# A change to a kernel

A Trainium2 kernel in Tile. Each change is traced through the code before it is run; then its result is given, and at the end why.

## The inputs

From the reference program:

~~~python
kernel_name = 'mk_decoder_preln_d1_seqx_r4_4b78f9'
~~~

The reference program's inputs, by name, type and shape:

~~~text
x: float32 [4, 512, 512]
ctx_1024: float32 [4, 512, 256]
L0_attn_w_qkv: float32 [1536, 512]
L0_attn_w_out: float32 [512, 512]
L0_attn_b_out: float32 [512]
L0_xattn_Wq: float32 [128, 256]
L0_xattn_bq: float32 [128]
L0_xattn_Wk: float32 [128, 256]
L0_xattn_bk: float32 [128]
L0_ffn_Wg: float32 [8, 512, 512]
L0_ffn_Wu: float32 [8, 512, 512]
L0_ffn_Wd: float32 [8, 512, 512]
L0_ffn_Ga: float32 [2, 512, 64]
L0_ffn_Gb: float32 [2, 64, 512]
L0_ffn_Ua: float32 [2, 512, 64]
L0_ffn_Ub: float32 [2, 64, 512]
L0_ffn_Da: float32 [2, 512, 64]
L0_ffn_Db: float32 [2, 64, 512]
L0_ffn_Wr: float32 [512, 8]
L0_ffn_temperature: float32 [1]
~~~

## The kernel

This version passes the check below. Parts that the changes do not touch are left out, as marked.

~~~python
import math
from contextlib import ExitStack
import concourse.bass as bass
import concourse.tile as tile
from concourse import mybir
from concourse.bass import ds, ts
from concourse.masks import make_identity
from concourse._compat import with_exitstack
F32 = mybir.dt.float32
F32R = mybir.dt.float32r
F16 = mybir.dt.float16
BF16 = mybir.dt.bfloat16
# ... lines 13 to 16 left out
AX = mybir.AxisListType
PSUM = bass.MemoryType.PSUM
DRAM = bass.MemoryType.DRAM
XN_ACT = True
MAX_DEBT = 2000.0
LEAD = 14
X_FIRST = True
LOAD = 6
# ... lines 25 to 35 stand in the diff
PAIRS_AT = {0: 4, 2: 0, 4: 6}
PLAN_AT = 3
LOAD_AT = 8
WORK_AT = 12
GATHERS = 3
P = 128
# ... lines 42 to 45 left out
VT = 2 * TILES
TABLE = {
    "upto": P,
# ... lines 49 to 57 left out
EPS = 1e-5
# ... lines 59 to 62 left out
def tile_decoder_layer(
    ctx: ExitStack,
# ... lines 65 to 83 left out
    Wr: bass.AP,
    temperature: bass.AP,
    tables_in: bass.AP,
    out: bass.AP,
):
    nc = tc.nc
    B, S, D = x.shape
    C = ctxT.shape[1]
    E = Wg.shape[0]
    NL, R, _ = GaT.shape
    NT = S // P
    ND = D // P
    NC = C // P
    NB = S // P
    HD = 32
    H = D // HD
    HG = P // HD
    VW = 2 * HD + 1
    SCALE = 1.0 / math.sqrt(HD)
    const = ctx.enter_context(tc.tile_pool(name="const", bufs=1))
    dram = ctx.enter_context(tc.tile_pool(name="dram", bufs=1, space=DRAM))
    xin = x.rearrange("b (i p) d -> b p i d", p=P)
    xout = out.rearrange("b (i p) d -> b p i d", p=P)
    rows_d = dram.tile([B * S, D + E], F32, name="rows_d")
    aT_d = [dram.tile([P, 2, NT, S], F32R, name=f"aT_d{b}") for b in range(B)]
# ... lines 109 to 115 stand in the diff
        nc.vector.tensor_tensor(dst, src, hi.bitcast(F32), ALU.subtract)
    clock = [0.0]
    def spend(moving):
        n = math.prod(moving.shape[1:])
        least = 25.0 if mybir.dt.size(moving.dtype) == 2 else 107.0
        passes = 2 if moving.dtype == F32 else 1
        clock[0] += passes * max(least, n / 2.4)
    def matmul(pm, stationary, moving, start, stop):
        nc.tensor.matmul(pm, stationary, moving, start=start, stop=stop)
        spend(moving)
    def transpose(pt, src, unit):
        nc.tensor.transpose(pt, src, unit)
        clock[0] += 54.0 * (1 if src.dtype == F32R else 2)
    def pause(ns):
        yield clock[0] + ns
    def mm3(pm, stat, mov, chunks):
        for c in chunks:
            sh, sl = stat(c)
            mh, ml = mov(c)
            matmul(pm, sh, mh, start=(c == chunks[0]), stop=False)
            matmul(pm, sh, ml, start=False, stop=False)
            matmul(pm, sl, mh, start=False, stop=(c == chunks[-1]))
            if c != chunks[-1]:
                yield MID
    def run(steps):
        for _ in steps:
            pass
    ident = const.tile([P, P], F32, name="ident")
    make_identity(nc, ident)
    identr = const.tile([P, P], F32R, name="identr")
    nc.vector.tensor_copy(identr, ident)
    mhalf = const.tile([P, 1], F32, name="mhalf")
    nc.gpsimd.memset(mhalf, -0.5)
    before = const.tile([P, E, E], F32, name="before")
    nc.gpsimd.memset(before, 0.0)
# ... lines 151 to 169 stand in the diff
    tiles = tails.enter_context(tc.tile_pool(name="tiles", bufs=4, side="right"))
    wo = tails.enter_context(tc.tile_pool(name="wo", bufs=4, side="right"))
    work = tails.enter_context(tc.tile_pool(name="work", bufs=3, side="right"))
    stat = tails.enter_context(tc.tile_pool(name="stat", bufs=4, side="right"))
    rt = tails.enter_context(tc.tile_pool(name="rt", bufs=1, side="right"))
    ps_m = tails.enter_context(tc.tile_pool(name="ps_m", bufs=2, space=PSUM, side="right"))
    def pm_tile(name):
        return ps_m.tile([P, 512], F32, tag="pm", name=f"pm_{name}")
    def pair(name, pool):
# ... lines 179 to 207 stand in the diff
        split_lo(lo, pt, hi)
    def transposed_tile(src, name):
        t = tiles.tile([P, 2, ND, P], F32R, tag="tile", name=name)
        transposed(src, t[:, 0], t[:, 1], name)
        return t
    def idle(count):
        for _ in range(count):
            yield None
    def router(b, logits):
        def new(shape, name):
            return rt.tile([P, *shape], F32, tag=name, name=f"{name}_{b}")
        def per_token(a):
            return a.unsqueeze(2).to_broadcast([P, NT, E])
        inh = new([NT, E], "inh")
        nc.vector.tensor_scalar(inh, logits, itemp, -80.0, ALU.mult, ALU.max)
        nc.scalar.activation(inh, inh, AF.Exp, scale=-1.0)
        nc.vector.tensor_scalar(inh, inh, 1.0, None, ALU.add)
        nc.vector.reciprocal(inh, inh)
        zone = new([NT, E], "zone")
        nc.vector.tensor_scalar(zone, inh, GOLDEN_LOWER, None, ALU.is_ge)
        nc.vector.scalar_tensor_tensor(zone, inh, GOLDEN_UPPER, zone, ALU.is_le, ALU.mult)
        dist = new([NT, E], "dist")
        nc.vector.tensor_scalar(dist, inh, GOLDEN_CENTER, None, ALU.subtract)
        nc.vector.scalar_tensor_tensor(dist, dist, -1.0, dist, ALU.mult, ALU.max)
        wz = new([NT, E], "wz")
        nc.scalar.activation(wz, dist, AF.Exp, scale=-1.0 / 0.1)
        fb = new([NT, E], "fb")
        nc.scalar.activation(fb, dist, AF.Exp, scale=-1.0 / 0.3)
        nc.vector.tensor_tensor(wz, wz, zone, ALU.mult)
        none = new([NT], "none")
        nc.vector.tensor_reduce(none, wz, AX.X, ALU.add)
        nc.vector.tensor_scalar(none, none, 1e-8, None, ALU.is_lt)
        rival = fb.unsqueeze(2).to_broadcast([P, NT, E, E])
# ... lines 241 to 250 left out
        nc.vector.tensor_reduce(rank, better, AX.X, ALU.add)
        nc.vector.scalar_tensor_tensor(fb, rank, 1.5, fb, ALU.is_lt, ALU.mult)
        picked = new([NT, E], "picked")
        nc.vector.scalar_tensor_tensor(
            picked, rank, 1.5, per_token(none), ALU.is_lt, ALU.mult
        )
        nc.vector.tensor_tensor(
            chosen[:, :, ds(b * NT, NT)],
# ... lines 259 to 262 left out
        def normalise(w, name):
            total = new([NT], name)
            nc.vector.tensor_reduce(total, w, AX.X, ALU.add)
            nc.vector.tensor_scalar(total, total, 1e-8, None, ALU.max)
            nc.vector.reciprocal(total, total)
            nc.vector.tensor_tensor(w, w, per_token(total), ALU.mult)
        normalise(fb, "fbsum")
        nc.vector.tensor_tensor(fb, fb, per_token(none), ALU.mult)
        nc.vector.tensor_scalar(none, none, -1.0, 1.0, ALU.mult, ALU.add)
        nc.vector.tensor_tensor(wz, wz, per_token(none), ALU.mult)
        nc.vector.tensor_tensor(wz, wz, fb, ALU.add)
        normalise(wz, "wsum")
        dma(rows_d[ds(b * S, S), D : D + E].rearrange("(i p) e -> p i e", p=P), wz)
    current_tails = set()
    projected = set()
    def tail(b):
        shared = {"routed": 0}
        current_tails.update(range(NT))
        split = (range(ND),) if b < B - 1 else (range(ND - 1), range(ND - 1, ND))
# ... lines 282 to 288 stand in the diff
            for c in range(ND):
                dma(w[c], w_d[3 * ND + c])
            shared["w"] = w
            aT = pair(f"aTr_{b}", half)
            for k in range(2):
                dma(aT[k], aT_d[b][:, k])
            shared["aT"] = aT
            for i in range(NT):
                shared["o", i] = tiles.tile([P, 2, ND, P], F32R, tag="tile", name=f"oT_{b}_{i}")
        def turn(i, chunks):
            o, t = os_[b][:, i, :, :].rearrange("p h d -> p (h d)"), shared["o", i]
            hi, lo = (t[:, k, ds(chunks[0], len(chunks)), :] for k in range(2))
            transposed(o, hi, lo, f"o_{b}_{i}_{chunks[0]}", chunks)
        def product(i, t, mov, chunks, name):
            row = xr[b][:, i, :]
            pm = pm_tile(name)
            yield from mm3(pm, lambda c: (t[:, 0, c, :], t[:, 1, c, :]), mov, chunks)
            nc.vector.tensor_tensor(row, row, pm, ALU.add)
        def project(i, chunks):
            w, t = shared["w"], shared["o", i]
            yield from product(
                i, t, lambda c: (w[c][:, 0, :], w[c][:, 1, :]), chunks, f"po_{b}_{i}_{chunks[0]}"
            )
        def most():
            load()
            yield from pause(EVICTED)
            for i in range(NT):
                turn(i, split[0])
# ... lines 317 to 321 left out
        def begin():
            if len(split) == 1:
                load()
                yield from pause(EVICTED)
            for i in range(NT):
                turn(i, split[-1])
                shared[i] = True
                yield
        def chain(i):
            while i not in shared:
                yield clock[0] + 300.0
            aT = shared["aT"]
# ... lines 334 to 340 stand in the diff
            xn = norm(f"x_{b}_{i}")
            projected.add(i)
            yield
            yield from pause(NORMED)
            t = transposed_tile(xn, f"x_{b}_{i}")
            yield
            yield from pause(EVICTED)
# ... lines 348 to 350 left out
            dma(xout[b, :, i, :], row)
            xn = norm(f"f_{b}_{i}")
            dma(rows_d[ds((b * NT + i) * P, P), 0:D], xn)
            yield
            yield from pause(NORMED)
            pt = pm_tile(f"tf_{b}_{i}")
            for c in range(ND):
                transpose(pt[:, ts(c, P)], xn[:, ts(c, P)], ident)
            xt = work.tile([P, D], F32, tag="xt", name=f"xtf_{b}_{i}", bufs=2)
            nc.scalar.copy(xt, pt)
            yield
            yield from pause(EVICTED)
            pm = pm_tile(f"lg_{b}_{i}")
            for c in range(ND):
                matmul(
                    pm[:, 0:E],
                    xt[:, ts(c, P)],
                    wr_raw[:, c, :],
# ... lines 369 to 371 left out
            nc.scalar.copy(shared["logits"][:, i, :], pm[:, 0:E])
# ... lines 373 to 394 left out
    class Slots:
        def __init__(self, pool, psum, tb, name):
            self.pool, self.psum, self.tb, self.name = pool, psum, tb, name
        def new(self, shape, dtype, tag, bufs=1):
            self.number = getattr(self, "number", 0) + 1
            return self.pool.tile(
                [P, *shape], dtype, tag=tag, name=f"{tag}{self.name}_{self.number}", bufs=bufs
            )
        def counts(self):
# ... lines 404 to 440 left out
            upto = [new([P], F32, f"upto{w}") for w in range(2)]
# ... lines 442 to 447 left out
        def part(self, k0, n, first=None):
# ... lines 449 to 545 left out
        return ps_x.tile([P, 512], F32, tag="pt", name=name)
    def gather(idx, name, pool, rows=B * S):
# ... lines 548 to 563 left out
    def raw_weights(e, pool, low_pool, psum):
        raws = []
        for k, w in enumerate((Wg, Wu, Wd)):
            raw = pool.tile([P, ND, D], F32, tag="wraw", name=f"wraw{e}_{k}")
            dma(raw, w[e].rearrange("(c p) f -> p c f", p=P))
            if e < NL:
# ... lines 570 to 575 left out
                hi, lo = low("lhi", F32R), low("llo", F32R)
                split_hi(hi, both)
                split_lo(lo, both, hi)
                st = low_pool.tile([P, D], F32R, tag="lst", name=f"lst{e}_{k}", bufs=1)
# ... lines 580 to 591 left out
    def load_expert(e):
        pieces = {}
        raws = raw_weights(e, wraw, pools.get("low"), turned_tile)
        for k, f in [(k, f) for f in range(ND) for k in range(2)] + [(2, f) for f in range(ND)]:
            hi = wsp.tile([P, D], F32R, tag="w", name=f"wh{e}_{k}_{f}")
            lo = wsp.tile([P, D], F32R, tag="w", name=f"wl{e}_{k}_{f}")
            if k < 2:
                src = raws[k][:, :, ts(f, P)]
                hi3, lo3 = (t.rearrange("p (c f) -> p c f", c=ND) for t in (hi, lo))
            else:
                src, hi3, lo3 = raws[k][:, f, :], hi, lo
# ... lines 603 to 606 left out
    def rows_in(e, h):
# ... lines 608 to 612 left out
        scales = []
        for i, k in enumerate(parts[h]):
            g = gather(ident_of[:, e, k : k + 1], f"_{e}_{k}", pools[h], (B - 1 + h) * S)
            pt = turned_tile(f"xt_{e}_{k}")
# ... lines 617 to 619 left out
            hi, lo = (t[:, :, ts(i, P)] for t in xt)
# ... lines 621 to 627 left out
    def up(e, h, w):
# ... lines 629 to 631 left out
        for f in range(ND):
            pg = ps_g.tile([P, S], F32, tag="pg", name=f"pg_{e}_{h}_{f}")[:, 0:n]
            pu = ps_g.tile([P, S], F32, tag="pu", name=f"pu_{e}_{h}_{f}")[:, 0:n]
            for k, p in ((0, pg), (1, pu)):
                hi, lo = w[k, f]
# ... lines 637 to 646 left out
            hi, lo = (
# ... lines 648 to 653 left out
    def down(e, h, w):
        mid, scales = mids[e, h], taken[e, h][1]
# ... lines 656 to 666 left out
    class Jobs:
# ... lines 668 to 697 left out
        def plan(self, number, small, psum):
            lists, tb = self.lists, self.lists.tb
            names = iter(range(1000))
            def new(shape, dtype=F32):
                n = next(names)
                return small.tile([P, *shape], dtype, tag=f"job{n}", name=f"job{n}_{len(made)}")
# ... lines 704 to 725 left out
            step = new([VT])
# ... lines 727 to 766 left out
            row = new([ND], I32)
# ... lines 768 to 775 left out
            scale = new([1])
# ... lines 777 to 780 left out
        def load(self, ks, pool):
            row = self.state[2]
            for k in ks:
                w = (Wg, Wu, Wd)[k]
                raw = pool.tile([P, ND, D], F32, tag="wraw", name=f"job_w{k}_{len(made)}")
# ... lines 786 to 799 left out
        def work(self):
            new, psum, row, g, scale, idx = self.state
            def turned(src, name):
                pt = psum(f"job_{name}_{len(made)}")
# ... lines 804 to 826 left out
    def step():
# ... lines 828 to 831 left out
        while k < len(fill):
# ... lines 833 to 835 left out
            got = next(fill[k], fill)
# ... lines 837 to 841 left out
            else:
                if got is MID:
                    current.append(fill[k])
                return True
        return False
    def steps_while(condition):
        while condition():
            if not step():
                clock[0] += 100.0
    os_ = {}
    done = set()
    last_tail = []
    with ExitStack() as s1:
        att = s1.enter_context(tc.tile_pool(name="att", bufs=1))
        aw = s1.enter_context(tc.tile_pool(name="aw", bufs=2))
        ast = s1.enter_context(tc.tile_pool(name="ast", bufs=3))
        proj = s1.enter_context(ExitStack())
        xap = proj.enter_context(tc.tile_pool(name="xap", bufs=2))
        wp = proj.enter_context(tc.tile_pool(name="wp", bufs=4))
        ps_s = s1.enter_context(tc.tile_pool(name="ps_s", bufs=2, space=PSUM))
        ps_t = s1.enter_context(tc.tile_pool(name="ps_t", bufs=2, space=PSUM))
        ps_v = s1.enter_context(tc.tile_pool(name="ps_v", bufs=2, space=PSUM))
        RING = 4
        qst = [att.tile([P, 2, S], F32R, name=f"qst{n}") for n in range(RING)]
        kst = [att.tile([P, 2, S], F32R, name=f"kst{n}") for n in range(RING)]
        maxes = [att.tile([P, NT, 2, HD], F32R, name=f"maxes{n}") for n in range(2)]
        for n in range(2):
            nc.gpsimd.memset(maxes[n].bitcast(F32), 0.0)
        block = att.tile([2 * NB, NB], F32, name="block")
        nc.vector.tensor_tensor(
            block, ident[0 : 2 * NB, 0:NB], ident[0 : 2 * NB, NB : 2 * NB], ALU.add
# ... lines 873 to 879 stand in the diff
        xTa, scr, vm = {}, {}, {}
        def weight(b, n, tag="w"):
            w = wp.tile([P, 2, D], F32R, tag="w", name=f"w{n}_{b}")
            if b > 0:
                dma(w, w_d[n])
                return w
# ... lines 886 to 901 stand in the diff
                dma(raw, w_outT[ts(c, P), :])
                inv = scale["inv"][:, c : c + 1]
                nc.scalar.activation(hi, raw, AF.Copy, scale=inv)
                nc.vector.scalar_tensor_tensor(
                    lo, raw, inv, hi.bitcast(F32), ALU.mult, ALU.subtract
                )
            dma(w_d[n], w)
            return w
        scale = {}
        wv_raw = tiles.tile([P, ND, D], F32, tag="o", name="wv_raw", bufs=1)
        def value_scales():
# ... lines 913 to 923 stand in the diff
                    matmul(
                        sums[:, 2 * k : 2 * k + 2],
                        squares[c][:, ts(k, P)],
                        ones[:, 0:2],
                        start=(c == 0),
                        stop=(c == ND - 1),
                    )
            col = const.tile([P, ND], F32, name="col")
            nc.vector.tensor_scalar(
                col,
                sums[:, 0 : 2 * ND].rearrange("p (k t) -> p k t", t=2)[:, :, 0],
                1e-30,
                None,
                ALU.max,
            )
            nc.gpsimd.tensor_tensor(col, col, mhalf.to_broadcast([P, ND]), ALU.pow)
            nc.vector.tensor_scalar(col, col, 32768.0 / math.sqrt(D), None, ALU.mult)
            nc.vector.tensor_scalar(
                col.bitcast(I32), col.bitcast(I32), 0x7F800000, None, ALU.bitwise_and
            )
            inv = const.tile([P, ND], F32, name="inv")
            nc.vector.reciprocal(inv, col)
            scale["inv"] = inv
# ... lines 947 to 975 stand in the diff
                yield from mm3(pm, lambda c: (w[:, 0, c, :], w[:, 1, c, :]), rows(xTa[b]), range(ND))
# ... lines 977 to 986 stand in the diff
            b, q = pairs[n]
            heads = ds(q % 2 * 2, 2)
            for k, dst in ((0, qst[n % RING]), (1, kst[n % RING])):
                sc = scr[b, q // 2, k]
                for row, part in enumerate((0, 0, 1) if k == 0 else (0, 1, 0)):
                    dma(
                        dst[ds(row * HD, HD), :, :],
                        sc[heads, :, part, :].rearrange("h d n -> d h n"),
                    )
        def project_v(b):
            vm[b] = []
            w = [weight(b, 2 * ND + c) for c in range(ND)]
            for i in range(NB):
                v = att.tile([P, H, VW], F16, tag="vm", name=f"vm_{b}_{i}", bufs=VM_BUFS)
                vm[b].append(v)
                nc.gpsimd.memset(v[:, :, HD : HD + 1], 1.0)
                pm = pm_tile(f"v_{b}_{i}")
                yield from mm3(
                    pm,
                    lambda c: (xTa[b][0][:, c, ts(i, P)], xTa[b][1][:, c, ts(i, P)]),
                    lambda c: (w[c][:, 0, :], w[c][:, 1, :]),
                    range(ND),
                )
                v3 = pm.rearrange("p (h d) -> p h d", h=H)
                nc.scalar.copy(v[:, :, 0:HD], v3)
                nc.vector.tensor_tensor(v[:, :, HD + 1 : VW], v3, v[:, :, 0:HD], ALU.subtract)
                yield
            vm[b].append(None)
        exs = {}
        def score_units(n):
            q_, k_ = qst[n % RING], kst[n % RING]
            nm = ast.tile([P, NT, 2, NB], F32, tag="nm", name=f"nm_{n}")
            for h in range(2):
                for i in range(NT):
                    sp = ps_s.tile([P, S], F32, tag="s", name=f"s_{n}_{h}_{i}")
                    matmul(
                        sp,
                        q_[0 : 3 * HD, h, ts(i, P)],
                        k_[0 : 3 * HD, h, :],
# ... lines 1026 to 1028 left out
                    nc.vector.tensor_reduce(
                        nm[:, i, h, :],
                        sp.rearrange("p (j k) -> p j k", j=NB),
                        AX.X,
# ... lines 1033 to 1035 left out
                    if h == 1 and i == NT - 1:
                        mx = maxes[n % 2]
                        nc.vector.tensor_copy(mx[:, :, :, 0:NB], nm)
                        nc.vector.tensor_tensor(
                            mx[:, :, :, NB : 2 * NB],
                            nm,
                            mx[:, :, :, 0:NB].bitcast(F32),
                            ALU.subtract,
                        )
                        low = ast.tile([P, NT, 2], F32, tag="low", name=f"low_{n}")
                        nc.vector.tensor_reduce(low, nm, AX.X, ALU.min)
                        ex = ast.tile([P, NT, 2, NB], F32, tag="ex", name=f"ex_{n}")
                        nc.vector.tensor_tensor(
                            ex, low.unsqueeze(3).to_broadcast([P, NT, 2, NB]), nm, ALU.subtract
                        )
                        nc.scalar.activation(ex, ex, AF.Exp, scale=SCALE)
# ... lines 1052 to 1058 stand in the diff
                )
            for h in range(2):
                nc.scalar.copy(
                    q_[3 * HD : 3 * HD + 2 * NB, h, :], pt[ds(h * HD, 2 * NB), :].bitcast(F32)
                )
        def all_scores():
            late = None
            for n in range(len(pairs)):
                units = score_units(n)
                for u in range(UNITS):
                    next(units)
# ... lines 1070 to 1076 stand in the diff
            avs = {}
            def values(n, h, j, ph, pl, ow, bw):
                b, q = pairs[n]
                head = 2 * q + h
                if j % 2 == 0:
                    avs[0] = ps_v.tile(
                        [P, NT, 2, HD + 1], F32, tag="av", name=f"av_{n}_{h}_{j}"
                    )
                av = avs[0]
                v = vm[b][j][:, head, :]
                for i in range(NT):
                    o = av[:, i, j % 2, :]
                    matmul(o, ph[:, ts(i, P)], v[:, 0 : HD + 1], start=True, stop=False)
                    matmul(
                        o[:, 0:HD], ph[:, ts(i, P)], v[:, HD + 1 : VW], start=False, stop=False
                    )
                    matmul(o, pl[:, ts(i, P)], v[:, 0 : HD + 1], start=False, stop=True)
                if j % 2 == 0:
                    return
                js = ds(j - 1, 2)
                w = bw[:, :, h, js]
                nc.vector.tensor_tensor(w, exs[n][:, :, h, js], av[:, :, :, HD], ALU.mult)
                nc.vector.tensor_tensor(
                    ow[:, :, js, :],
                    av[:, :, :, 0:HD],
                    w.unsqueeze(3).to_broadcast([P, NT, 2, HD]),
# ... lines 1103 to 1113 stand in the diff
                    if h == 1:
                        rl = ast.tile([P, NT, 2], F32, tag="rl", name=f"rl_{n}")
                        nc.vector.tensor_reduce(rl, bw, AX.X, ALU.add)
                        nc.vector.reciprocal(rl, rl)
                        og = os_[b][:, :, ds(2 * q, 2), :]
                        nc.gpsimd.tensor_tensor(
                            og, og, rl.unsqueeze(3).to_broadcast([P, NT, 2, HD]), ALU.mult
                        )
            for n, (b, q) in enumerate(pairs):
                if q == 0:
                    os_[b] = tiles.tile([P, NT, H, HD], F32, tag="o", name=f"o_{b}", bufs=1)
                q_, k_ = qst[n % RING], kst[n % RING]
                bw = ast.tile([P, NT, 2, NB], F32, tag="bw", name=f"bw_{n}")
                for h in range(2):
                    ow = aw.tile([P, NT, NB, HD], F32, tag="ow", name=f"ow_{n}_{h}")
                    for j in range(NB):
                        if len(pend) > LAG:
                            values(*pend.pop(0))
                        st = ps_t.tile([P, S], F32, tag="st", name=f"st_{n}_{h}_{j}")
                        matmul(
                            st,
                            k_[0 : 3 * HD + 2 * NB, h, ts(j, P)],
                            q_[0 : 3 * HD + 2 * NB, h, :],
# ... lines 1137 to 1139 left out
                        p32 = aw.tile([P, S], F32, tag="p32", name=f"p32_{n}_{h}_{j}", bufs=3)
                        nc.scalar.activation(p32, st, AF.Exp, scale=SCALE)
                        ph = aw.tile([P, S], F16, tag="ph", name=f"ph_{n}_{h}_{j}", bufs=4)
                        nc.scalar.activation(ph, st, AF.Exp, scale=SCALE)
                        pl = aw.tile([P, S], F16, tag="pl", name=f"pl_{n}_{h}_{j}", bufs=4)
                        nc.gpsimd.tensor_tensor(pl, p32, ph, ALU.subtract)
# ... lines 1146 to 1150 left out
        def cross_projections():
            for k, src in enumerate((WqT, WkT)):
                raw = raw_tile(f"wx{k}_raw")[:, 0 : NC * P].rearrange("p (c d) -> p c d", c=NC)
# ... lines 1154 to 1156 left out
        def cross_weights(b):
            def hl_tile(name):
                return tiles.tile([P, 2, S], F32R, tag="tile", name=f"{name}_{b}")
            cT = [hl_tile(f"cT{c}") for c in range(NC)]
            for c in range(NC):
                raw = raw_tile(f"cr_{b}_{c}")
# ... lines 1163 to 1183 left out
            def turn(i):
                transposed(
                    ps[i], aT[0][:, :, ts(i, P)], aT[1][:, :, ts(i, P)], f"x_{b}_{i}"
                )
            for i in range(NT):
                pm = pm_tile(f"xs_{b}_{i}")
                yield from mm3(
                    pm,
                    lambda c: (qk[0][:, 0, ts(i, P)], qk[0][:, 1, ts(i, P)]),
# ... lines 1193 to 1195 left out
                nm = stat.tile([P, 1], F32, tag="xnm", name=f"xnm_{b}_{i}")
                nc.vector.tensor_reduce(nm, pm, AX.X, ALU.max, negate=True)
                ls = stat.tile([P, 1], F32, tag="xls", name=f"xls_{b}_{i}")
                p = raw_tile(f"xp_{b}_{i}")
                nc.scalar.activation(p, pm, AF.Exp, bias=nm, accum_out=ls)
                nc.vector.reciprocal(ls, ls)
                nc.vector.tensor_scalar(p, p, ls, None, ALU.mult)
                ps.append(p)
                yield
                if i > 0:
                    turn(i - 1)
                    yield
            yield from pause(EVICTED)
            turn(NT - 1)
            for w in range(2):
                dma(aT_d[b][:, w], aT[w])
            yield
        def project(b):
            yield from input_norm(b)
            for g in range(ND):
                yield from project_qk(b, g)
            yield from project_v(b)
# ... lines 1218 to 1232 stand in the diff
                while current_tails:
                    yield clock[0] + 300.0
                yield from cross_weights(b)
                crossed.add(b)
        def last():
            while current_tails or B - 1 not in crossed:
                yield clock[0] + 300.0
            most, rest = tail(B - 1)
            last_tail.extend(rest)
            yield from first_lists(lists)
            while len(done) < SPLIT_AFTER:
# ... lines 1244 to 1257 stand in the diff
                b = u // (H * NB)
                if u % (H * NB) == 0:
                    if b == 0:
                        fill.extend((rest(), cross_stream(CROSS[0])))
                    if b + 1 < B:
                        steps_while(lambda: len(vm.get(b, ())) <= NB)
                        fill.append(project(b + 1))
                if b > 0 and u % (H * NB) == LAG + 1:
                    steps_while(lambda: b - 1 not in crossed)
                    fill[0:0] = tail(b - 1)
                    fill.append(cross_stream(CROSS[b]))
                    if b == B - 1:
                        steps_while(lambda: len(vm.get(b, ())) <= NB)
                        proj.close()
                        lists = s1.enter_context(tc.tile_pool(name="lists", bufs=1))
# ... lines 1273 to 1287 stand in the diff
            run(scores)
            run(values)
            steps_while(lambda: fill)
    sl = ctx.enter_context(ExitStack())
    slp = sl.enter_context(tc.tile_pool(name="slp", bufs=1))
    s3 = ctx.enter_context(ExitStack())
    wraw = s3.enter_context(tc.tile_pool(name="wraw", bufs=2))
    wsp = s3.enter_context(tc.tile_pool(name="wsp", bufs=WSP))
    pools[0] = s3.enter_context(tc.tile_pool(name="ffn0", bufs=1))
# ... lines 1297 to 1299 left out
    second = Slots(slp, turned_tile, slot_tables(slp, "2"), "2")
    def early():
        while len(projected) < NT:
            yield clock[0] + 300.0
        yield from rows_in(order[0], 0)
# ... lines 1305 to 1311 stand in the diff
    tails.close()
    s2 = ctx.enter_context(ExitStack())
    pools[1] = s2.enter_context(tc.tile_pool(name="ffn1", bufs=1, side="right"))
    pools["job"] = s2.enter_context(tc.tile_pool(name="job", bufs=2, side="right"))
    pools["low"] = s2.enter_context(tc.tile_pool(name="low", bufs=1, side="right"))
    ps_o = s2.enter_context(tc.tile_pool(name="ps_o", bufs=2, space=PSUM, side="right"))
    run(second.counts())
    run(second.part(0, SECOND, held))
    run(second.experts(order[0], FIRST))
    number = slp.tile([P, 1], F32, name="number")
    assert JOBS == 1
    units = [(e, h) for e in order for h in range(2)]
    run(rows_in(*units[1]))
    for n, (e, h) in enumerate(units):
        if n > 0:
            run(up(e, h, w[e]))
# ... lines 1328 to 1333 left out
        if n == WORK_AT:
            jobs.load((2,), wraw)
            jobs.work()
        if n in PAIRS_AT:
            run(second.experts(PAIRS_AT[n], FIRST))
        if 0 < n and n + 1 < len(units):
            run(rows_in(*units[n + 1]))
        if n > 0:
            down(*units[n - 1], w[units[n - 1][0]])
        if h == 0 and n + 2 < len(units):
# ... lines 1344 to 1360 left out
_OUTS = [((4, 512, 512), "float32")]
# ... lines 1362 to 1377 left out
def kernel(**inputs):
# ... lines 1379 to 1412 left out
    for name, value in laid_out.items():
        a = _np.ascontiguousarray(value)
        arrays[f"in_{name}_dram"] = a
        args.append(
            nc.dram_tensor(
# ... lines 1418 to 1420 left out
    for i, (shape, dtype) in enumerate(_OUTS):
        dt = _mybir.dt.from_np(_np.dtype(dtype))
        args.append(nc.dram_tensor(f"out_{i}_dram", shape, dt, kind="ExternalOutput").ap())
# ... lines 1424 to 1426 left out
    got = tuple(r.results[0][f"out_{i}_dram"] for i in range(len(_OUTS)))
    return got[0]
~~~

## The check

Each version is built for the chip and then run in the instruction-level simulator with its race detector on. The run must end, and the outputs must be finite and agree with the reference within bounds. A version can fail by a data race, a semaphore race, a deadlock, NaN or inf, wrong values, a read of memory that it has not written, or a refusal by the build. The simulator fills memory that was never written with NaN and refuses most reads of bytes that still belong to an earlier tile. Tile gives a tile its slot at its first write; tiles of one tag take their slots in the order in which the code first writes them, while other ready work may be reordered; a deadlock over slots is found when the kernel is built.

## Change 1, to the kernel above

~~~diff
--- before.py
+++ after.py
@@ -25,11 +25,12 @@
 PITCH = (1900.0, 1900.0, 1900.0, 1700.0)
 LEAST_PITCH = 1300.0
 NORMED = 6000.0
-EVICTED = 2500.0
+EVICTED = 1500.0
 LAG = 3
 VM_BUFS = 8
 MID = "mid"
 WSP = 24
+WARM = 32
 SPLIT_AFTER = 6
 CROSS = ((0,), (1,), (2,), (3,))
 ORDER = [2, 3, 4, 0, 1, 5, 6, 7]
@@ -109,7 +110,7 @@
     w_d = [dram.tile([P, 2, D], F32R, name=f"w_d{n}") for n in range(4 * ND)]
     def dma(dst, src):
         dst, src = (t.bitcast(F32) if t.dtype == F32R else t for t in (dst, src))
-        nc.sync.dma_start(dst, src)
+        return nc.sync.dma_start(dst, src)
     def split_hi(dst, src):
         nc.scalar.copy(dst, src)
     def split_lo(dst, src, hi):
@@ -151,19 +152,21 @@
     for e in range(1, E):
         nc.gpsimd.memset(before[:, e, 0:e], 1.0)
     bq_sb = const.tile([P, 1], F32, name="bq_sb")
-    nc.gpsimd.dma_start(bq_sb, bq)
     bk_sb = const.tile([P, 1], F32, name="bk_sb")
-    nc.gpsimd.dma_start(bk_sb, bk)
     bo_sb = const.tile([P, D], F32, name="bo_sb")
-    nc.gpsimd.dma_start(bo_sb, b_out.to_broadcast([P, D]))
-    temp_sb = const.tile([P, 1], F32, name="temp_sb")
-    nc.gpsimd.dma_start(temp_sb, temperature.to_broadcast([P, 1]))
     wr_raw = const.tile([P, ND, E], F32, name="wr_raw")
-    nc.gpsimd.dma_start(wr_raw, Wr.rearrange("(c p) e -> p c e", p=P))
     itemp = const.tile([P, 1], F32, name="itemp")
-    nc.vector.reciprocal(itemp, temp_sb)
+    def constants():
+        dma(bq_sb, bq)
+        dma(bk_sb, bk)
+        dma(bo_sb, b_out.to_broadcast([P, D]))
+        dma(wr_raw, Wr.rearrange("(c p) e -> p c e", p=P))
+        dma(itemp, temperature.to_broadcast([P, 1]))
+        nc.vector.reciprocal(itemp, itemp)
     chosen = const.tile([P, E, B * NT], BF16, name="chosen")
     nc.gpsimd.memset(chosen, 0.0)
+    warm = const.tile([P, 512], BF16, name="warm")
+    nc.vector.memset(warm, 0.0)
     tails = ctx.enter_context(ExitStack())
     xrp = tails.enter_context(tc.tile_pool(name="xrp", bufs=1, side="right"))
     half = tails.enter_context(tc.tile_pool(name="half", bufs=2, side="right"))
@@ -179,29 +182,36 @@
         return tuple(pool.tile([P, 4, 512], F32R, tag="half", name=f"{name}_{w}") for w in "hl")
     def raw_tile(name):
         return work.tile([P, 512], F32, tag="raw", name=name)
+    pm = pm_tile("warm")
+    for _ in range(WARM):
+        nc.tensor.matmul(pm, warm[:, 0:P], warm, start=True, stop=True)
     xr = {}
-    def normed(src, dst, name):
-        st = stat.tile([P, 6], F32, tag="bn", name=f"bn{name}")
-        nc.vector.bn_stats(st, src)
-        mv = stat.tile([P, 2], F32, tag="mv", name=f"mv{name}")
-        nc.vector.bn_aggr(mv, st)
-        var = stat.tile([P, 1], F32, tag="var", name=f"var{name}")
-        nc.vector.tensor_scalar(var, mv[:, 1:2], EPS, None, ALU.add)
-        r0 = stat.tile([P, 1], F32, tag="r0", name=f"r0{name}")
-        nc.gpsimd.tensor_tensor(r0, var, mhalf, ALU.pow)
-        t = stat.tile([P, 1], F32, tag="rt", name=f"rt{name}")
-        nc.vector.scalar_tensor_tensor(t, r0, var, r0, ALU.mult, ALU.mult)
+    def normed(rows, name):
+        n = len(rows)
+        def new(shape, tag):
+            return stat.tile([P, NT, *shape], F32, tag=tag, name=f"{tag}{name}")[:, 0:n]
+        st = new([6], "bn")
+        mv = new([2], "mv")
+        for k, (src, _) in enumerate(rows):
+            nc.vector.bn_stats(st[:, k], src)
+            nc.vector.bn_aggr(mv[:, k], st[:, k])
+        var, r0, t, nm = (new([], tag) for tag in ("var", "r0", "rt", "nmr"))
+        nc.vector.tensor_scalar(var, mv[:, :, 1], EPS, None, ALU.add)
+        nc.gpsimd.tensor_tensor(r0, var, mhalf.to_broadcast([P, n]), ALU.pow)
+        nc.vector.tensor_tensor(t, r0, r0, ALU.mult)
+        nc.vector.tensor_tensor(t, t, var, ALU.mult)
         nc.vector.tensor_scalar(t, t, -0.5, 1.5, ALU.mult, ALU.add)
         nc.vector.tensor_tensor(t, r0, t, ALU.mult)
-        if XN_ACT:
-            nm = stat.tile([P, 1], F32, tag="nmr", name=f"nmr{name}")
-            nc.vector.scalar_tensor_tensor(nm, mv[:, 0:1], -1.0, t, ALU.mult, ALU.mult)
-            nc.scalar.activation(dst, src, AF.Identity, bias=nm, scale=t)
-        else:
-            nc.vector.tensor_scalar(dst, src, mv[:, 0:1], t, ALU.subtract, ALU.mult)
-    def transposed(src, hi, lo, name, chunks=range(ND)):
+        nc.vector.scalar_tensor_tensor(nm, mv[:, :, 0], -1.0, t, ALU.mult, ALU.mult)
+        for k, (src, dst) in enumerate(rows):
+            scale, bias = t[:, k : k + 1], nm[:, k : k + 1]
+            if k % 4 < 2:
+                nc.scalar.activation(dst, src, AF.Identity, bias=bias, scale=scale)
+            else:
+                nc.vector.tensor_scalar(dst, src, scale, bias, ALU.mult, ALU.add)
+    def transposed(src, hi, lo, name, chunks=range(ND), psum=pm_tile):
         n = len(chunks)
-        pt = pm_tile(f"t{name}")[:, 0 : n * P].rearrange("p (c k) -> p c k", c=n)
+        pt = psum(f"t{name}")[:, 0 : n * P].rearrange("p (c k) -> p c k", c=n)
         for k, c in enumerate(chunks):
             transpose(pt[:, k, :], src[:, ts(c, P)], ident)
         split_hi(hi, pt)
@@ -282,7 +292,7 @@
         def load():
             shared["logits"] = rt.tile([P, NT, E], F32, tag="logits", name=f"logits_{b}")
             xr[b] = xrp.tile([P, NT, D], F32, tag="xr", name=f"xr{b}")
-            dma(xr[b], xin[b])
+            tc.keep_in_program_order(dma(xr[b], xin[b]))
             for i in range(NT):
                 nc.gpsimd.tensor_tensor(xr[b][:, i, :], xr[b][:, i, :], bo_sb, ALU.add)
             w = [wo.tile([P, 2, D], F32R, tag="wo", name=f"wo{c}_{b}") for c in range(ND)]
@@ -334,7 +344,7 @@
             row = xr[b][:, i, :]
             def norm(name):
                 xn = raw_tile(f"xn{name}")
-                normed(row, xn, name)
+                normed([(row, xn)], name)
                 return xn
             yield from pause(EVICTED)
             yield from project(i, split[-1])
@@ -873,7 +883,7 @@
         )
         for n in range(RING):
             for h in range(2):
-                nc.vector.tensor_copy(
+                nc.scalar.copy(
                     kst[n][3 * HD : 3 * HD + 2 * NB, h, :].rearrange("r (j k) -> r j k", j=NB),
                     block.unsqueeze(2).to_broadcast([2 * NB, NB, P]),
                 )
@@ -886,16 +896,22 @@
             hi, lo = w[:, 0, :], w[:, 1, :]
             if n < 2 * ND:
                 g, k = n // 2, n % 2
-                raw = raw_tile(f"wraw{n}")
+                if n in (2, 3):
+                    raw = tiles.tile([P, D], F32, tag="tile", name=f"wraw{n}")
+                else:
+                    raw = raw_tile(f"wraw{n}")
                 src = w_qkvT[:, ds(k * D + g * P, P)].rearrange("(c p) f -> p c f", p=P)
                 dma(raw.rearrange("p (c f) -> p c f", c=ND), src)
                 split_hi(hi, raw)
-                split_lo(lo, raw, hi)
+                if n < 4:
+                    nc.gpsimd.tensor_tensor(lo, raw, hi.bitcast(F32), ALU.subtract)
+                else:
+                    split_lo(lo, raw, hi)
             elif n < 3 * ND:
                 raw = raw_tile(f"wraw{n}")
                 nc.vector.tensor_tensor(raw, wv_raw[:, n - 2 * ND, :], scale["row"], ALU.mult)
                 split_hi(hi, raw)
-                split_lo(lo, raw, hi)
+                nc.gpsimd.tensor_tensor(lo, raw, hi.bitcast(F32), ALU.subtract)
             else:
                 c = n - 3 * ND
                 raw = raw_tile(f"wraw{n}")
@@ -913,11 +929,11 @@
             dma(wv_raw, w_qkvT[:, 2 * D : 3 * D].rearrange("(c p) f -> p c f", p=P))
             ones = const.tile([P, P], F32R, name="ones")
             nc.gpsimd.memset(ones.bitcast(F32), 1.0)
-            sums = pm_tile("scales")
+            sums = ps_t.tile([P, S], F32, tag="st", name="scales")
             squares = []
             for c in range(ND):
                 sq = tiles.tile([P, D], F32R, tag="tile", name=f"sq{c}")
-                nc.scalar.activation(sq, wv_raw[:, c, :], AF.Square)
+                nc.gpsimd.tensor_tensor(sq, wv_raw[:, c, :], wv_raw[:, c, :], ALU.mult)
                 squares.append(sq)
             for k in range(ND):
                 for c in range(ND):
@@ -947,29 +963,49 @@
             diag = tiles.tile([P, ND, P], F32R, tag="tile", name="diag")
             for c in range(ND):
                 nc.vector.tensor_scalar(diag[:, c, :], ident, col[:, c : c + 1], None, ALU.mult)
-            row = pm_tile("row")
+            row = ps_t.tile([P, S], F32, tag="st", name="scale_row")
             matmul(
                 row, ones, diag.rearrange("p c f -> p (c f)"), start=True, stop=True
             )
             scale["row"] = row
+        def st_tile(name):
+            return ps_t.tile([P, S], F32, tag="st", name=f"st_{name}")
         def input_norm(b):
             hl = xTa[b] = pair(f"xTa_{b}", xap)
-            for i0 in range(0, NT, 2):
-                raws = {}
-                for i in (i0, i0 + 1):
-                    raws[i] = xap.tile([P, D], F32, tag="xa", name=f"x_{b}_{i}", bufs=2)
-                    dma(raws[i], xin[b, :, i, :])
-                    normed(raws[i], raws[i], f"a_{b}_{i}")
+            step = NT if b == 0 else 2
+            for i0 in range(0, NT, step):
+                turn = range(i0, i0 + step)
+                if b == 0:
+                    x0 = half.tile([P, NT, D], F32, tag="half", name="x0")
+                    raws = {i: x0[:, i, :] for i in turn}
+                else:
+                    raws = {
+                        i: xap.tile([P, D], F32, tag="xa", name=f"x_{b}_{i}", bufs=2) for i in turn
+                    }
+                for i in turn:
+                    got = dma(raws[i], xin[b, :, i, :])
+                    if b > 0:
+                        tc.keep_in_program_order(got)
+                normed([(raws[i], raws[i]) for i in turn], f"a_{b}_{i0}")
                 yield from pause(NORMED)
-                for i in (i0, i0 + 1):
+                for i in turn:
                     transposed(
-                        raws[i], hl[0][:, :, ts(i, P)], hl[1][:, :, ts(i, P)], f"a_{b}_{i}"
+                        raws[i],
+                        hl[0][:, :, ts(i, P)],
+                        hl[1][:, :, ts(i, P)],
+                        f"a_{b}_{i}",
+                        psum=st_tile if b == 0 and i < 2 else pm_tile,
                     )
                     yield
             yield from pause(EVICTED)
         def rows(hl):
             return lambda c: (hl[0][:, c, :], hl[1][:, c, :])
         def project_qk(b, g):
+            evs = []
+            def keep(k, ev):
+                sc = dram.tile([HG, HD, 2, S], F32R, tag="sc", name=f"sc{k}_{b}_{g}", bufs=16)
+                dma(sc.rearrange("h d t n -> (h d) t n"), ev)
+                scr[b, g, k] = sc
             for k in range(2):
                 w = weight(b, 2 * g + k).rearrange("p t (c f) -> p t c f", c=ND)
                 pm = pm_tile(f"qk{k}_{b}_{g}")
@@ -977,10 +1013,18 @@
                 ev = aw.tile([P, 2, S], F32R, tag="ev", name=f"ev{k}_{b}_{g}")
                 split_hi(ev[:, 0, :], pm)
                 split_lo(ev[:, 1, :], pm, ev[:, 0, :])
-                sc = dram.tile([HG, HD, 2, S], F32R, tag="sc", name=f"sc{k}_{b}_{g}", bufs=16)
-                dma(sc.rearrange("h d t n -> (h d) t n"), ev)
-                scr[b, g, k] = sc
+                if b == 0 and g == 0:
+                    dst = (qst, kst)[k][0]
+                    for h in range(2):
+                        for row, part in enumerate((0, 0, 1) if k == 0 else (0, 1, 0)):
+                            dma(dst[ds(row * HD, HD), h, :], ev[ds(h * HD, HD), part, :])
+                evs.append(ev)
+                if b > 0 or g > 0:
+                    keep(k, ev)
                 yield
+            if b == 0 and g == 0:
+                for k in range(2):
+                    keep(k, evs[k])
         pairs = [(b, q) for b in range(B) for q in range(H // 2)]
         UNITS = 2 * NB
         def stack(n):
@@ -1052,7 +1096,10 @@
                         exs[n] = ex
                     yield
             yield from idle(2)
-            pt = pm_tile(f"mx_{n}").bitcast(F32R)
+            if n == 0:
+                pt = ps_t.tile([P, S], F32, tag="st", name="mx_0").bitcast(F32R)
+            else:
+                pt = pm_tile(f"mx_{n}").bitcast(F32R)
             for i in range(NT):
                 transpose(
                     pt[0 : 2 * HD, ts(i, P)], mx[:, i, :, :].rearrange("p h r -> p (h r)"), identr
@@ -1070,7 +1117,10 @@
                     if late is not None and next(late, late) is late:
                         late = None
                     yield
-                late = units
+                if n == 0:
+                    run(units)
+                else:
+                    late = units
             run(late)
         def value_units():
             pend = []
@@ -1103,11 +1153,11 @@
                     ALU.mult,
                 )
                 if j == NB - 1:
-                    nc.vector.tensor_reduce(
-                        os_[b][:, :, head, :],
-                        ow.rearrange("p i j d -> p i d j"),
-                        AX.X,
-                        ALU.add,
+                    nc.gpsimd.tensor_tensor(
+                        ow[:, :, 0:2, :], ow[:, :, 0:2, :], ow[:, :, 2:4, :], ALU.add
+                    )
+                    nc.gpsimd.tensor_tensor(
+                        os_[b][:, :, head, :], ow[:, :, 0, :], ow[:, :, 1, :], ALU.add
                     )
                     if h == 1 and b == B - 1:
                         done.add(q)
@@ -1218,15 +1268,16 @@
         scores = all_scores()
         run(input_norm(0))
         run(project_qk(0, 0))
-        stack(0)
+        value_scales()
         stack(1)
-        value_scales()
-        run(project_qk(0, 1))
-        stack(2)
-        stack(3)
+        scored = 0
+        def score(upto):
+            nonlocal scored
+            while scored < upto:
+                next(scores, None)
+                scored += 1
+        score(UNITS + 1)
         run(project_v(0))
-        for _ in range(2 * UNITS):
-            next(scores)
         crossed = set()
         def cross_stream(batches):
             for b in batches:
@@ -1244,14 +1295,15 @@
                 yield clock[0] + 300.0
             yield from most
         def rest():
-            for g in range(2, ND):
+            constants()
+            for g in range(1, ND):
                 yield from project_qk(0, g)
             cross_projections()
             yield
             for c in range(ND):
                 weight(0, 3 * ND + c)
-        with tc.manual_schedule(engines={mybir.EngineType.PE}):
-            stacked = 4
+        with ExitStack():
+            stacked = 2
             values = value_units()
             due = clock[0]
             for u in range(len(pairs) * UNITS):
@@ -1273,15 +1325,22 @@
                         fill.append(last())
                 while stacked < len(pairs) and UNITS * stacked <= u + LEAD + LOAD:
                     m = pairs[stacked]
-                    steps_while(lambda: (m[0], m[1] // 2, 1) not in scr)
+                    if (m[0], m[1] // 2, 1) not in scr:
+                        if UNITS * stacked > u + UNITS + 3:
+                            break
+                        steps_while(lambda: (m[0], m[1] // 2, 1) not in scr)
                     stack(stacked)
                     stacked += 1
                 if u % (H * NB) == 0:
                     steps_while(lambda: len(vm.get(b, ())) <= NB)
                 due = max(due + PITCH[b], clock[0] - MAX_DEBT)
                 next(values)
-                if u + LEAD >= 2 * UNITS:
-                    next(scores, None)
+                if stacked < len(pairs):
+                    score(min(scored + 2, u + 1 + LEAD, UNITS * stacked))
+                else:
+                    score(min(scored + 2, u + 1 + LEAD))
+                if (u + 1) % UNITS == 0:
+                    score(u + UNITS + 4)
                 while clock[0] < due and step():
                     pass
                 clock[0] = max(clock[0], due - PITCH[b] + LEAST_PITCH)
@@ -1305,7 +1364,7 @@
         yield from pause(NORMED)
         yield from up(order[0], 0, w[order[0]])
     projected.clear()
-    with tc.manual_schedule(engines={mybir.EngineType.PE}):
+    with ExitStack():
         fill.extend(last_tail)
         fill.append(early())
         steps_while(lambda: fill)
~~~

### Trace

1. The diff, in order.
 - Constants: `EVICTED` 2500 to 1500; new `WARM = 32`.
 - `dma` returns its instruction.
 - Constant loads move into `constants()`, on the sync queue. `temp_sb` goes, and `itemp` is inverted in place.
 - A bf16 `warm` tile of 1 KiB per partition feeds 32 matmuls into one `pm` tile.
 - `normed` takes a list of rows, with stat tiles `[P, NT, ...]`. `transposed` takes a `psum` argument.
 - `xr[b]` load is passed to `keep_in_program_order`.
 - The `kst` block copies move to ScalarE.
 - `weight`: raws 2 and 3 use tag `tile`; some `lo` parts are written by GpSimd.
 - `value_scales`: squares on GpSimd; `scales` and `scale_row` in `ps_t`, tag `st`.
 - `input_norm(0)` handles four rows through `x0` in `half`, with two transposes in `st`.
 - `project_qk(0, 0)` fills ring entry 0 directly from `ev`.
 - `mx_0` moves to `st`; pair 0 finishes its scores at once.
 - The sum over `ow` becomes two GpSimd adds.
 - Start-up order, the `score` helper, the `stacked` conditions and `rest()` (now g from 1) change. Both PE `manual_schedule` blocks become `ExitStack()`.

2. Are the constants written before use? `constants()` is the first act of `rest()`, and `fill.extend((rest(), cross_stream(CROSS[0])))` puts it first. The printed `project_qk` applies no bias. `bo_sb` is read in `load()` of tail 0, inserted at u = 68; `itemp` and `wr_raw` are read only in tails. `rest()` yields no clock times, so as printed nothing makes the next generator overtake it. The DMAs of `constants()` write SBUF only. Lines 804 to 841 are partly left out and are not guessed at.

3. Warm matmuls: stationary `[128,128]`, moving `[128,512]`, output 512 fp32, exactly one 2 KiB bank. `nc.vector.memset(warm, 0.0)` writes the operand. Each has `start=True`, so nothing stale is added, and the tile is never read.

4. `normed` with n = 4: `st[:, k]` is `[P,6]`, `mv[:, k]` is `[P,2]`, and `mv[:, :, 1]` is `[P,4]`, matching `mhalf.to_broadcast([P, n])`. The result is `t = r0*(1.5-0.5*r0*r0*var)` and `nm = -mean*t`. Both ACT (`scale*x+bias`) and DVE (`x*scale+bias`) then give the same value. With n = 1, k = 0 picks ACT as before. The local name `step` in `input_norm` hides the function only there, and no call to it stands inside.

5. Slots of `half` (2): `x0` is 4*512*4 = 8192 bytes, like the other tiles. Its last readers are the four transposes, all issued before any `aT` pair. It holds no slot against them.

6. `ps_t` has two slots. The order of `st` tiles is: two for rows 0 and 1, `scales`, `scale_row`, `mx_0`, then value tiles. Could `scale_row`, still needed by weights 8 to 11, block `mx_0`? `scales` ends with `col`, so `mx_0` takes that slot. The first value tile comes after `run(project_v(0))`, where `nc.vector.tensor_tensor(raw, ..., scale["row"], ...)` reads the row for the last time. PSUM remains 2+2+2+2 = 8 banks.

7. Slots of `tile` (4): sq0 to sq3, then `diag`, which needs the `scales` matmuls to have read a square; those depend only on squares and `ones`. wraw2 and wraw3 follow in `project_qk(0, 1)`. `wv_raw` (tag `o`, one slot) is last read in `project_v(0)`, before `os_[0]` is first written.

8. GpSimd operands: `lo`, `raw`, `hi`, `sq`, `ow` and `os_` all lie in SBUF. The DVE keeps `scale["row"]`, which is PSUM. The Trainium skill's PSUM page bars GpSimd only from PSUM. A power-of-two scale derived from squares tolerates a rounding difference, since the inverse goes into `w_out`.

9. Direct fill of pair 0: for h = 0, 1, `ev[ds(h * HD, HD), part, :]` is `[32,512]`, copied into rows 0, 32 and 64 of ring 0. `stack` would take heads 0, 1 from `sc` with the same part order (0,0,1) and (0,1,0). Two `ev` slots hold ev0 and ev1 until both `keep` calls; the next `ev` comes later. Rows 96 to 103 of `kst` come from the ScalarE copy, and those of `qst` from `mx_0`.

10. Score counts. UNITS = 8. `score(9)`: calls 1 to 8 are pair 0; call 9 runs `run(units)` (idles and maxima), then the first unit of pair 1, stacked just before. The maxima of pair 0 therefore precede u = 0.

11. Is pair 1 ready at u = 8? Its late part takes three `next` calls: idle, idle, transposes. These fall on units 0, 1 and 2 of pair 2, i.e. scored = 19. At u = 7, `score(u + UNITS + 4)` gives exactly 19. In general u = 8m-1 gives 8(m+1)+3, the exact need for pair m. This holds with no spare, and suffices.

12. Is the forced score ahead of stacking? At u = 7 pair 2 must be stacked. The break requires 16 > u + 11, true through u = 4; at u = 5, `steps_while` drives `rest()` until `(0,1,1)` exists. In general pair m+1 is forced at u = 8m-3, before 8m-1. Earlier scoring is capped by `UNITS * stacked`. At the tail, extra `next(scores, None)` calls are harmless.

13. Ring reuse: pair k is stacked no earlier than u = 8k-20, while pair k-4 is last read at u = 8k-25. `ex` (3 slots): `ex_{n+3}` is written near scored 8n+32, so u is at least 8n+17, beyond the last value read of pair n at u = 8n+11.

14. `os_` has one slot. `os_[1]` is first written when unit 67 is popped, at u = 71. In code order the four turns of `os_[0]` come before that write if they are issued in u = 68 to 70. `begin` loads at u = 68 and pauses 1500 instead of 2500, so the turns come earlier. Each turn costs 4*108 = 432 ns against roughly 1100 ns spare per unit. They fit, though extra score units can eat about 213 ns.

15. The `ow` sum: blocks 0,1 plus 2,3, then 0 plus 1, gives the sum of all four. The second add reads the first's output on the same partitions, hence the same Q7 core, and Tile adds the wait.

16. PE scheduling freed: in `values`, eight column groups share one bank, each with `start=True`, then two accumulating matmuls. The PSUM page says a second open group's first matmul clears the other's bits. Could group i+1 start, on `ph`, before group i's `pl` matmul? That would give wrong sums. Dependencies are tracked per bank, and two TensorE instructions in one bank are kept in queue order, so the groups stay closed one after another. Slots per tag go in code order; no slot cycle was found.

17. Left-out lines (step dispatch, cross weights, the SBUF total) cannot be checked. The printed growth is about 1 KiB for `warm` plus well under 1 KiB of stats. `keep_in_program_order` receives a real instruction, since `dma` now returns one.

18. Weighing: no certain fault was found. The riskiest new access is the accumulation in the `av` bank with the PE order freed, closed by bank-level ordering of the matmuls on `o = av[:, i, j % 2, :]`. Next is pair m's maxima, closed exactly by `score(u + UNITS + 4)`. The forecast is a pass, with leftover risk in scheduling deadlock and in wrong values.

Verdict before the run: it passes the check (chance of passing: 77 in 100).

### Result

The version passed the check.

## Why change 1 passed

A near version read memory that it had not written, or went out of bounds:

~~~text
RuntimeError: Attempt to read data for sbuf tensor qst1_160 (id: 19) accessed memory that's uninitialized
~~~

From that version to this one (the hunks that bear on the fault; 16 others are left out):

~~~diff
--- before.py
+++ after.py
@@ -1240,5 +1270,5 @@
         run(project_qk(0, 0))
         value_scales()
-        run(project_v(0))
+        stack(1)
         scored = 0
         def score(upto):
@@ -1247,9 +1277,6 @@
                 next(scores, None)
                 scored += 1
-        score(UNITS + 3)
-        stack(1)
-        run(project_qk(0, 1))
-        stack(2)
-        stack(3)
+        score(UNITS + 1)
+        run(project_v(0))
         crossed = set()
         def cross_stream(batches):
@@ -1299,5 +1326,8 @@
                 while stacked < len(pairs) and UNITS * stacked <= u + LEAD + LOAD:
                     m = pairs[stacked]
-                    steps_while(lambda: (m[0], m[1] // 2, 1) not in scr)
+                    if (m[0], m[1] // 2, 1) not in scr:
+                        if UNITS * stacked > u + UNITS + 3:
+                            break
+                        steps_while(lambda: (m[0], m[1] // 2, 1) not in scr)
                     stack(stacked)
                     stacked += 1
@@ -1306,5 +1336,10 @@
                 due = max(due + PITCH[b], clock[0] - MAX_DEBT)
                 next(values)
-                score(min(scored + 2, u + 1 + LEAD))
+                if stacked < len(pairs):
+                    score(min(scored + 2, u + 1 + LEAD, UNITS * stacked))
+                else:
+                    score(min(scored + 2, u + 1 + LEAD))
+                if (u + 1) % UNITS == 0:
+                    score(u + UNITS + 4)
                 while clock[0] < due and step():
                     pass
~~~

The easiest place to break is the first score unit of pair 1. Its matmul reads `q_[0 : 3 * HD, h, ts(i, P)]` from `qst[1]`, and on the first trip only `stack(1)` writes rows 0 to 95 of that entry. With `UNITS = 2 * NB` = 8, calls 1 to 8 of `scores` cover pair 0 and call 9 opens pair 1.

The near version ran `score(UNITS + 3)`, 11 calls, and only then `stack(1)`. Calls 9 to 11 thus read ring entry 1 before any instruction wrote it. The message names `qst1`, and says that the memory is uninitialized. Tile orders a read after a write that the code has already issued, and cannot supply one that comes later. That rule follows from the code and the message together.

Here `stack(1)` stands before `score(UNITS + 1)`, and its source `scr[0, 0, k]` was filled by `keep` in `project_qk(0, 0)`. In the loop, `min(scored + 2, u + 1 + LEAD, UNITS * stacked)` keeps scoring inside stacked pairs. The forced `score(u + UNITS + 4)` reaches 19 at u = 7, inside pair 2, which is forced at u = 5 because 16 > 5 + 11 is false.

The trace in hindsight. The forecast was right. Step 10 decided it: call 9 reads pair 1, "stacked just before". Steps 11 and 12 close the same risk in the loop; 19, u = 4 and u = 5 recount correctly. Recounts of 8n+17, 8n+11, u = 71 and 432 ns also hold. The pass settles the doubt over PE order, for the simulator, and the doubt over slot deadlock, for the build. Step 16 rested partly on an assumption about how the builder orders two TensorE writes to one bank; step 2 left the dispatch code unseen, and step 17 left the SBUF total and other omitted lines unchecked. Behaviour on the chip was not run.

To carry over. When a change moves the calls of a generator that reads a ring ahead of or behind the calls that fill it, number the generator's calls and check that each entry's fill is issued before the first call that reads it, both in the prologue and at the loop's forced catch-up.
